# A change to a kernel

A Trainium2 kernel in raw Bass for eight cores. Each change is traced through the code before it is run; then its result is given, and at the end why.

## The inputs

From the reference program:

~~~python
kernel_name = 'mk_sandwich_d1_jaxref_1024_826f98'
def setup_inputs(seed: int = 0):
    np.random.seed(seed)
    _w = jnp.asarray
    def _L0_attn_setup():
        import math
        import jax, jax.numpy as jnp
        import numpy as np
        N_HEAD = 16
        STEP_DIM = 4
        def _make_mask(T):
            m = jnp.tril(jnp.ones((T, T), dtype=jnp.float32))
            cols = jnp.arange(T)
            keep_col = cols % STEP_DIM != STEP_DIM - 1
            return m * keep_col[None, :].astype(jnp.float32)
        key = jax.random.key(seed)
        ks = jax.random.split(key, 9)
        B, T, C = (2, 2048, 1024)
        s = 1.0 / math.sqrt(C)
        return {'x': jax.random.normal(ks[0], (B, T, C), dtype=jnp.float32), 'Wq': jax.random.normal(ks[1], (C, C), dtype=jnp.float32) * s, 'bq': jnp.zeros((C,), dtype=jnp.float32), 'Wk': jax.random.normal(ks[2], (C, C), dtype=jnp.float32) * s, 'bk': jnp.zeros((C,), dtype=jnp.float32), 'Wv': jax.random.normal(ks[3], (C, C), dtype=jnp.float32) * s, 'bv': jnp.zeros((C,), dtype=jnp.float32), 'Wp': jax.random.normal(ks[4], (C, C), dtype=jnp.float32) * s, 'bp': jnp.zeros((C,), dtype=jnp.float32)}
    _L0_attn_in = _L0_attn_setup()
    def _L0_ffn_setup():
        import jax, jax.numpy as jnp
        import numpy as np
        NUM_OPS, B, T, D = (8, 8, 512, 1024)
        key = jax.random.key(seed)
        k1, k2, k3, k4 = jax.random.split(key, 4)
        x = jax.random.normal(k1, (B, T, D), dtype=jnp.float32)
        W = jax.random.normal(k2, (NUM_OPS, D, D), dtype=jnp.float32) * 0.02
        b = jnp.zeros((NUM_OPS, D), dtype=jnp.float32)
        logits = 0.001 * jax.random.normal(k3, (NUM_OPS,), dtype=jnp.float32)
        u = jax.random.uniform(k4, (NUM_OPS,), dtype=jnp.float32, minval=1e-06, maxval=1.0 - 1e-06)
        return {'x': x, 'W': W, 'b': b, 'logits': logits, 'u': u}
    _L0_ffn_in = _L0_ffn_setup()
    _d = {
        "L0_attn_x": _L0_attn_in["x"],
        "L0_attn_Wq": _L0_attn_in["Wq"],
        "L0_attn_bq": _L0_attn_in["bq"],
        "L0_attn_Wk": _L0_attn_in["Wk"],
        "L0_attn_bk": _L0_attn_in["bk"],
        "L0_attn_Wv": _L0_attn_in["Wv"],
        "L0_attn_bv": _L0_attn_in["bv"],
        "L0_attn_Wp": _L0_attn_in["Wp"],
        "L0_attn_bp": _L0_attn_in["bp"],
        "L0_ffn_W": _L0_ffn_in["W"],
        "L0_ffn_b": _L0_ffn_in["b"],
        "L0_ffn_logits": _L0_ffn_in["logits"],
        "L0_ffn_u": _L0_ffn_in["u"],
    }
    _x0 = _d["L0_attn_x"]
    _d["L0_attn_x"] = jax.random.normal(jax.random.fold_in(jax.random.key(seed), 1), (4, 4096, 1024), dtype=_x0.dtype)
    del _x0
    return _d
~~~

## The kernel

This version passes the check below. Parts that the changes do not touch are left out, as marked.

~~~python
import numpy as np
import ml_dtypes
import concourse.bass as bass
import concourse.mybir as mybir
from concourse.bass_utils import run_bass_kernel_spmd
from concourse.bass_core_rust import IndirectOffsetOnAxis
F32 = mybir.dt.float32
BF16 = mybir.dt.bfloat16
I32 = mybir.dt.int32
AF = mybir.ActivationFunctionType
ALU = mybir.AluOpType
AX = mybir.AxisListType
B, T, C, H, D = 4, 4096, 1024, 16, 64
KT = 3072
TQ = 2048
NT = 4
# ... lines 17 to 26 left out
        key = 128 * j + np.arange(128)
# ... lines 28 to 42 left out
FIRST, LAST = [], []
for _t in range(NT):
    for _hp in range(8):
        FIRST.append(len(STEPS) // 2)
        STEPS += [(8 * _t + _hp, parts) for parts in steps_of(_t)]
        LAST.append(len(STEPS) // 2 - 1)
# ... lines 49 to 54 stand in the diff
def unit_us(u):
    return {"K": 1.32, "Q": 1.73, "V": 1.73, "N": 0.4, "C": 0.2, "O": 1.73, "F": 1.73}[u[0]]
def proj_units(n):
    q = [("Q", n, e) for e in range(8)]
    k0, k1 = [[("K", g, e) for e in range(8)] for g in (2 * n, 2 * n + 1)]
    v0, v1 = [[("V", g, sc, eh) for sc in range(3) for eh in range(2)] for g in (2 * n, 2 * n + 1)]
# ... lines 61 to 64 left out
def lead_units():
# ... lines 66 to 68 left out
    v = [("V", g, sc, eh) for g in (0, 1) for sc in range(3) for eh in range(2)]
# ... lines 70 to 74 left out
def post_units():
    o = [[("O", s, eh) for eh in range(2)] for s in range(16)]
    f = [[("F", s, eh) for eh in range(2)] for s in range(16)]
    mid = o[0] + o[1]
# ... lines 79 to 86 stand in the diff
    for u in units:
        n = 8 if u[0] in "KQVOF" else 1
        for c in range(n):
            here = out.setdefault(first + int(count * done / total), [])
            if here and here[-1][0] == u:
                here[-1] = (u, here[-1][1], c + 1)
            else:
                here.append((u, c, c + 1))
            done += unit_us(u) / n
    return out
def whole(u):
    return (u, 0, 8 if u[0] in "KQVOF" else 1)
def step_us(s):
    return sum(w for _, _, w, _ in STEPS[s][1]) / 512
def clock(fills):
    begin, end, now = [], {}, 0.0
    for m in range(NP):
        begin.append(now)
        wide = step_us(2 * m) + step_us(2 * m + 1)
        pe = 0.2 + 0.22 * wide
        for u, c0, c1 in fills.get(m, []):
            pe += unit_us(u) * (c1 - c0) / whole(u)[2]
            end[u] = now + pe
        pe += 0.1 + 0.44 * wide
        now += max(pe, 0.2 + 1.07 * wide)
    begin.append(now)
    return begin, end
# ... lines 114 to 122 left out
TILES = token_tiles()
Q_TILE = [6, 10, 20, 30]
KV_TILE = [0, 3, 14, 17, 24, 27, 34, 37]
def make_order():
    ln = {i: 5.0 + 2.7 * i for i in range(10)}
    lead, end, now = lead_units(), {}, 0.0
    for u in lead:
# ... lines 130 to 132 left out
        end[u] = now
    lead_us = now + 1.0
    ln = {i: x - lead_us for i, x in ln.items()}
    end = {u: x - lead_us for u, x in end.items()}
# ... lines 137 to 147 stand in the diff
    for t in (0, 1):
        q_free, kv_free = end["Q", t + 1, 7], end["V", 2 * t + 2, 2, 1]
        ln.update({Q_TILE[t + 2] + i: max(q_free - 4.0, ln[Q_TILE[t + 2] - 1] + 4.0) + 4.2 * i for i in range(4)})
        ln.update({KV_TILE[2 * t + 4] + i: max(kv_free - 4.0, ln[KV_TILE[2 * t + 4] - 1] + 4.0) + 4.2 * i for i in range(3)})
        ln.update({KV_TILE[2 * t + 5] + i: start[t + 1] - 2.0 + 5.0 * i for i in range(3)})
    pe, dve, act, pool, sp = [], [], [], [], []
    for i, u in enumerate(lead):
        if u[0] == "T":
            pe.append((-200.0 + i, "turnin", u[1]))
        else:
            pe.append((-200.0 + i, "unit", whole(u)))
    for m in range(NP):
        pe.append((m, "qk", m))
# ... lines 161 to 168 stand in the diff
            act.append((x + 0.1, "feature", u[1]))
        elif u[0] in "KQ":
            by_act = (u[1] // 2 if u[0] == "K" else u[1]) < 3
            (act if by_act else dve).append((x + 0.1, "evict", u))
        elif u[0] == "V":
            dve.append((x + 0.1, "evict", u))
        elif u[0] == "N":
            e4 = end[u[1], u[2], 4 * u[3] + 3]
# ... lines 177 to 179 left out
            if u[1:] in (("K", 3, 1), ("K", 5, 1), ("K", 7, 1), ("Q", 0, 1)):
                dve.append((x + 0.6, "bound", u[2] // 2))
        elif u[0] == "C":
            dve.append((x + 0.1, "cmax", u[1]))
# ... lines 184 to 212 stand in the diff
        x = ln[i]
        dve.append((x, "stats", i))
        if i < 10:
            act.append((x + 2.0, "rstd", i))
            dve.append((x + 3.3, "apply", i))
        else:
            act.append((x + 2.4, "rstd", i))
            dve.append((x + 4.3, "apply", i))
            sp.append((x + 5.3, "feature", i))
            if i + 3 < 40:
                sp.append((x + 5.4, "token", i + 3))
    sp.append((-400.0, "consts", 0))
    for i in range(10):
        sp.append((-399.0 + i, "token", i))
    sp.append((-393.5, "consts", 1))
    for i in range(3):
        sp.append((-250.0 + i, "token", 10 + i))
# ... lines 230 to 234 left out
    for m in range(NP):
        for a in range(2):
            x = begin[m] + 0.4 + 1.1 * a
            act.append((x, "exp", 2 * m + a))
            if masked(2 * m + a):
                pool.append((x + 1.1, "mask", 2 * m + a))
# ... lines 241 to 251 stand in the diff
    pool.append((end["V", 7, 2, 1] + 0.5, "bf", 0))
    sp.append((end["V", 7, 2, 1] + 0.5, "biases", 0))
    return [sorted(q, key=lambda item: item[0]) for q in (pe, dve, act, pool, sp)]
PE_Q, DVE_Q, ACT_Q, POOL_Q, SP_Q = make_order()
def numbers(queue, *kinds):
    out = {}
    for _, kind, key in queue:
        if kind in kinds:
            out[key] = len(out) + 1
    return out
UNITS = [part[0] for _, kind, part in PE_Q if kind == "unit" and part[1] == 0]
UNIT_N = {u: i + 1 for i, u in enumerate(UNITS)}
EVD_N = numbers(DVE_Q, "evict")
EVA_N = numbers(ACT_Q, "evict")
SQ_N = numbers(DVE_Q, "square")
SQUARES = list(SQ_N)
NORM_N = numbers(DVE_Q, "norm")
# ... lines 269 to 274 stand in the diff
    xkv_d = nc.dram_tensor("xkv", [KT, C], F32, kind="ExternalInput").ap()
    wq_d = nc.dram_tensor("wq", [C, C], F32, kind="ExternalInput").ap()
    wk_d = nc.dram_tensor("wk", [C, C], F32, kind="ExternalInput").ap()
# ... lines 278 to 287 left out
    out_d = nc.dram_tensor("out", [TQ, C], F32, kind="ExternalOutput").ap()
    zscr_d = nc.dram_tensor("zscr", [32, C], F32, kind="Internal").ap()
# ... lines 290 to 310 left out
    def over(name, shape, dt, home, skip=0):
        return nc.alloc_sbuf_tensor_at(name, shape, dt, offset=place[home] + skip)
    Ksb = sb("Ksb", [128, 8, 8, 384], BF16)
    Vsb = sb("Vsb", [128, 24, 1040], BF16)
    QY = sb("QY", [128, NT, 8, 512], BF16)
    wkb = sb("wkb", [128, 8, C], BF16)
    wqb = sb("wqb", [128, 8, C], BF16)
    wvb = sb("wvb", [128, 8, C], BF16)
# ... lines 319 to 321 left out
    yev = [sb(f"yev{i}", [65, C], F32) for i in range(2)]
    zb = sb("zb", [64, C], F32)
# ... lines 324 to 331 left out
    cst = sb("cst", [128, 2], F32)
# ... lines 333 to 343 left out
    zr = sb("zr", [128, 2, 8], F32)
    zi = sb("zi", [128, 2, 8], F32)
# ... lines 346 to 350 left out
    xs_in = [over(f"xin{i}", [128, C], F32, "Vsb", 18 * 2080 + 4096 * i) for i in range(3)]
    fmQ = over("fmQ", [128, 8, 512], BF16, "Ksb", 6 * 6144)
    xs_lead = xs_in + [over(f"xq{i}", [128, C], F32, "QY", 8192 + 4096 * i) for i in range(6)] + [over("xz", [128, C], F32, "zb")]
    tok = [over(f"tok{i}", [128, C], BF16, "Ksb", 6 * 6144 + 8192 + 2048 * i) for i in range(2)]
    wpb = over("wpb", [128, 8, C], BF16, "wqb")
    wfb = over("wfb", [128, 8, C], BF16, "wkb")
    bpb = over("bpb", [128, C], F32, "wvb")
    bfb = over("bfb", [128, C], F32, "wvb", 4096)
    zf = over("zf", [128, C], F32, "wvb", 8192)
    ff = over("ff", [128, C], F32, "wvb", 12288)
# ... lines 361 to 370 stand in the diff
    s_tok = [sem(f"s_tok{i}") for i in range(3)]
    s_turnin = sem("s_turnin")
    s_feat = sem("s_feat")
# ... lines 374 to 380 left out
    s_bf = sem("s_bf")
    s_bp = sem("s_bp")
# ... lines 383 to 392 left out
    s_unit = sem("s_unit")
# ... lines 394 to 403 left out
    s_exp = sem("s_exp")
    s_mask = sem("s_mask")
    s_pv = sem("s_pv")
    s_ycopy = sem("s_ycopy")
    s_zrow = [sem(f"s_zrow{i}") for i in range(2)]
    s_zinv = sem("s_zinv")
    s_zout = sem("s_zout")
    s_zback = sem("s_zback")
    s_ynorm = sem("s_ynorm")
    s_res = [sem(f"s_res{i}") for i in range(4)]
# ... lines 414 to 418 left out
    s_x1 = sem("s_x1")
# ... lines 420 to 423 left out
    s_ln3 = sem("s_ln3")
    s_turn = [sem(f"s_turn{i}") for i in range(2)]
    s_fadd = sem("s_fadd")
    s_fbn = sem("s_fbn")
    s_fstat = sem("s_fstat")
    s_flog = sem("s_flog")
# ... lines 430 to 435 stand in the diff
            return (s_eva, EVA_N[u]) if u in EVA_N else (s_evd, EVD_N[u])
        if u[0] == "N":
            return s_norm, NORM_N[u]
        if u[0] == "C":
            return s_cmax, u[1] + 1
        return (s_zadd, ZADD_N[u[1:]]) if u[0] == "O" else (s_fadd, FADD_N[u[1:]])
# ... lines 442 to 446 left out
    def turn_bank(i):
        return sps[i % 2][:, (i // 2) % 2, :].bitcast(BF16).rearrange("p (c f) -> p c f", c=8)
    def tensor_engine():
        PE = nc.tensor
        def wait_tiles(first, count):
            if first < 10:
                PE.wait_ge(s_feat, first + count)
            else:
                for i in (first + count - 2, first + count - 1):
                    PE.wait_ge(s_fm[i % 2], 16 * (i // 2 - 4))
        def turnin(i):
            PE.wait_ge(s_apply, i + 1)
            if i >= 4:
                PE.wait_ge(s_feat, i - 3)
            for c in range(8):
                mm = PE.transpose(turn_bank(i)[:, c, :], tok[i % 2][:, 128 * c:128 * c + 128], cbf[:, 160:288])
            mm.then_inc(s_turnin, 1)
        def unit(part):
# ... lines 465 to 467 left out
            if n > 2 and c0 == 0:
                free_sem, free_n = evicted(UNITS[n - 3])
                PE.wait_ge(free_sem, free_n)
            if u[0] == "K":
# ... lines 472 to 476 left out
                for c in range(c0, c1):
                    mm = PE.matmul(ps[:, 0:384], wkb[:, c, 128 * e:128 * e + 128], fm[g % 2][:, c, :],
                                   start=(c == 0), stop=(c == 7))
            elif u[0] == "Q":
# ... lines 481 to 483 left out
                for c in range(c0, c1):
                    if t == 0 and e == 0 and c % 4 == 0:
                        PE.wait_ge(s_w["wq", c // 4], 16)
                    mm = PE.matmul(ps[:], wqb[:, c, 128 * e:128 * e + 128], fmQ[:, c, :],
                                   start=(c == 0), stop=(c == 7))
            elif u[0] == "V":
                _, g, sc, eh = u
                for c in range(c0, c1):
                    if (g, sc, eh) == (0, 0, 0) and c % 4 == 0:
                        PE.wait_ge(s_w["wv", c // 4], 16)
                    mm = PE.matmul(ps[:], fm[g % 2][:, c, 128 * sc:128 * sc + 128],
                                   wvb[:, c, 512 * eh:512 * eh + 512], start=(c == 0), stop=(c == 7))
            elif u[0] == "N":
                w = 384 if u[1] == "K" else 512
                PE.wait_ge(s_sq, SQ_N[u])
                for j in range(4):
                    mm = PE.matmul(ps[32 * j:32 * j + 32, 0:w], cbf[:, 0:32], ksq[:, w * j:w * j + w],
                                   start=True, stop=True, tile_position=(0, 32 * j))
            elif u[0] == "C":
                PE.wait_ge(s_bnd, 4 * (u[1] + 1))
                mm = PE.matmul(ps[:, 0:8], cbf[:, 32:160], prodm[:], start=True, stop=True)
            elif u[0] == "O":
                _, s, eh = u
# ... lines 507 to 509 left out
                for c in range(c0, c1):
                    if s == 0 and eh == 0 and c % 4 == 0:
                        PE.wait_ge(s_w["wp", c // 4], 16)
                    mm = PE.matmul(ps[:], QY[:, t, c, 128 * j:128 * j + 128],
                                   wpb[:, c, 512 * eh:512 * eh + 512], start=(c == 0), stop=(c == 7))
            else:
                _, s, eh = u
                if eh == 0 and c0 == 0:
                    PE.wait_ge(s_turn[s % 2], 16 * (s // 2 + 1))
                for c in range(c0, c1):
                    if s == 0 and eh == 0:
                        PE.wait_ge(s_wf[c], 16)
                    mm = PE.matmul(ps[:], ln3T[s % 2][:, c, :],
# ... lines 523 to 525 left out
        def qk(m):
            for s in (2 * m, 2 * m + 1):
# ... lines 528 to 531 left out
                if s >= 2:
                    PE.wait_ge(s_exp, s - 1)
                for c, n0, w, off in parts:
# ... lines 535 to 537 left out
                    mm = PE.matmul(sps[s % 2][:, 1, off:off + w], Ksb[64:128, g, hp, kc:kc + 128],
                                   QY[64:128, t, hp, n0:n0 + w], start=True, stop=True, tile_position=(64, 0))
                mm.then_inc(s_qk, 1)
        def qk_ready(t):
            for u in (("K", 2 * t, 7), ("K", 2 * t + 1, 7), ("Q", t, 7)):
                ev_sem, ev_n = evicted(u)
                PE.wait_ge(ev_sem, ev_n)
        def pv(m):
            k, _ = STEPS[2 * m]
            t, hp = k // 8, k % 8
            if m == FIRST[k]:
                if hp == 0:
                    PE.wait_ge(s_evd, EVD_N["V", 2 * t + 1, 2, 1])
                if t == 3 and hp == 0:
                    PE.wait_ge(s_fixed, 4)
                if k > 0:
                    PE.wait_ge(s_ycopy, k)
            for s in (2 * m, 2 * m + 1):
                if masked(s):
                    PE.wait_ge(s_mask, MASK_N[s])
                else:
                    PE.wait_ge(s_exp, s + 1)
                _, parts = STEPS[s]
                for c, n0, w, off in parts:
                    first = s == 2 * FIRST[k]
                    final = s == 2 * LAST[k] + 1 and off + w == 428
                    for hd in range(2):
                        h = 2 * hp + hd
                        mm = PE.matmul(yab[0:65, 512 * hd + n0:512 * hd + n0 + w],
# ... lines 567 to 572 stand in the diff
                unit(key)
            elif kind == "turnin":
# ... lines 575 to 582 stand in the diff
            x, st = x_of(i), lnst[:, i % 2, :]
            if i < 10:
                V.wait_ge(s_lead[i], 16)
            else:
                V.wait_ge(s_tok[i % 3], 16 * ((i - 10) // 3 + 1))
            V.bn_stats(out=st[:, 0:6], in_=x[:, 0:512]).then_inc(s_bn, 1)
            V.bn_stats(out=st[:, 6:12], in_=x[:, 512:1024]).then_inc(s_bn, 1)
            V.wait_ge(s_bn, 2 * i + 2)
            V.bn_aggr(out=st[:, 12:14], in_=st[:, 0:12]).then_inc(s_stat, 1)
        def apply(i):
            st = lnst[:, i % 2, :]
# ... lines 594 to 598 left out
            V.tensor_scalar(out=tok[i % 2][:], in0=x_of(i)[:], scalar1=st[:, 12:13], scalar2=st[:, 15:16],
                            op0=ALU.subtract, op1=ALU.mult).then_inc(s_apply, 1)
        def evict(u):
            ps = pj[UNIT_N[u] % 2]
            V.wait_ge(s_unit, UNIT_N[u])
            if u[0] == "V":
                _, g, sc, eh = u
                if u == ("V", 0, 0, 0):
                    V.wait_ge(s_bv, 16)
                dst = Vsb[:, 3 * g + sc, :].rearrange("p (h c) -> p h c", c=65)[:, 8 * eh:8 * eh + 8, 0:64]
                V.tensor_tensor(out=dst, in0=ps[:].rearrange("p (h c) -> p h c", c=64),
                                in1=bvb[:, 512 * eh:512 * eh + 512].rearrange("p (h c) -> p h c", c=64),
                                op=ALU.add).then_inc(s_evd, 1)
            elif u[0] == "K":
                _, g, e = u
                V.tensor_scalar(out=Ksb[:, g, e, :], in0=ps[:, 0:384], scalar1=bkc[:, e:e + 1], scalar2=None,
                                op0=ALU.add).then_inc(s_evd, 1)
# ... lines 616 to 619 left out
        def square(u):
            _, what, n, half = u
            ev_sem, ev_n = evicted((what, n, 4 * half + 3))
# ... lines 623 to 631 left out
        def norm(u):
            _, what, n, half = u
# ... lines 634 to 650 left out
            V.tensor_scalar(out=cc[:], in0=pj[UNIT_N["C", n] % 2][:, 0:8], scalar1=1e-12, scalar2=None,
                            op0=ALU.max).then_inc(s_cmax, 1)
# ... lines 653 to 691 left out
        def zadd(key):
            s, eh = key
# ... lines 694 to 702 left out
        def zstat(s):
            st = zst[:, s % 2, :]
# ... lines 705 to 709 left out
        def x1(s):
            st, xt = zst[:, s % 2, :], xst[:, s % 2, :]
# ... lines 712 to 717 left out
            for eh in range(2):
                V.bn_stats(out=xt[:, 6 * eh:6 * eh + 6], in_=xr[s % 4][:, 512 * eh:512 * eh + 512]).then_inc(s_xbn, 1)
            V.wait_ge(s_xbn, 2 * s + 2)
            V.bn_aggr(out=xt[:, 12:14], in_=xt[:, 0:12]).then_inc(s_xstat, 1)
        def layer3(s):
            xt = xst[:, s % 2, :]
            V.wait_ge(s_xroot, s + 1)
            if s > 0:
                V.wait_ge(s_turn[(s - 1) % 2], 16 * ((s - 1) // 2 + 1))
            V.tensor_scalar(out=ln3[:], in0=xr[s % 4][:], scalar1=xt[:, 12:13], scalar2=xt[:, 15:16],
                            op0=ALU.subtract, op1=ALU.mult).then_inc(s_ln3, 1)
        def fadd(key):
            s, eh = key
            u = ("F", s, eh)
            if u == ("F", 0, 0):
                V.wait_ge(s_bf, 16)
            V.wait_ge(s_unit, UNIT_N[u])
            if s > 0:
                V.wait_ge(s_fin, 2 * s - 1)
            V.tensor_tensor(out=ff[:, 512 * eh:512 * eh + 512], in0=pj[UNIT_N[u] % 2][:],
                            in1=bfb[:, 512 * eh:512 * eh + 512], op=ALU.add).then_inc(s_fadd, 1)
        def fstat(s):
            st = fst[:, s % 2, :]
            for eh in range(2):
                V.wait_ge(s_fadd, FADD_N[s, eh])
                V.bn_stats(out=st[:, 6 * eh:6 * eh + 6], in_=ff[:, 512 * eh:512 * eh + 512]).then_inc(s_fbn, 1)
            V.wait_ge(s_fbn, 2 * s + 2)
            V.bn_aggr(out=st[:, 12:14], in_=st[:, 0:12]).then_inc(s_fstat, 1)
        def final(s):
            st, x = fst[:, s % 2, :], xr[s % 4]
            V.wait_ge(s_froot, s + 1)
            V.scalar_tensor_tensor(out=x[:], in0=ff[:], scalar=st[:, 15:16], in1=x[:],
                                   op0=ALU.mult, op1=ALU.add).then_inc(s_fin, 1)
            V.scalar_tensor_tensor(out=sml[:, s % 4, 1:2], in0=st[:, 12:13], scalar=st[:, 15:16],
                                   in1=sml[:, s % 4, 0:1], op0=ALU.mult, op1=ALU.add).then_inc(s_fin, 1)
# ... lines 753 to 758 stand in the diff
                V.memset(cst[:, 1:2], -LOG8).then_inc(s_fixed, 1)
                V.memset(Vsb[:, 0:18, :].rearrange("p t (h c) -> p (t h) c", c=65)[:, :, 64:65],
                         1.0).then_inc(s_fixed, 1)
# ... lines 762 to 794 left out
            elif kind == "x1":
                x1(key)
            elif kind == "ln3":
                layer3(key)
            elif kind == "fadd":
# ... lines 800 to 807 stand in the diff
            st = lnst[:, i % 2, :]
            A.wait_ge(s_stat, i + 1)
            A.activation(out=st[:, 14:15], in_=st[:, 13:14], func=AF.Ln, bias=cst[:, 0:1],
                         scale=1.0).then_inc(s_logv, 1)
            A.wait_ge(s_logv, i + 1)
            A.activation(out=st[:, 15:16], in_=st[:, 14:15], func=AF.Exp, scale=-0.5).then_inc(s_rstd, 1)
        def feature(i):
            A.wait_ge(s_turnin, i + 1)
            A.activation(out=fm_view(i), in_=turn_bank(i), func=AF.Copy).then_inc(s_feat, 1)
        def zroot(s):
            st = zst[:, s % 2, :]
            A.wait_ge(s_zstat, s + 1)
            A.activation(out=st[:, 14:15], in_=st[:, 13:14], func=AF.Ln, bias=cst[:, 0:1],
                         scale=1.0).then_inc(s_zlog, 1)
            A.wait_ge(s_zlog, s + 1)
            A.activation(out=st[:, 15:16], in_=st[:, 14:15], func=AF.Exp, scale=-0.5).then_inc(s_zroot, 1)
        def x1root(s):
            st = xst[:, s % 2, :]
            A.wait_ge(s_xstat, s + 1)
            A.activation(out=st[:, 14:15], in_=st[:, 13:14], func=AF.Ln, bias=cst[:, 0:1],
                         scale=1.0).then_inc(s_xlog, 1)
            A.wait_ge(s_xlog, s + 1)
            A.activation(out=st[:, 15:16], in_=st[:, 14:15], func=AF.Exp, scale=-0.5).then_inc(s_xroot, 1)
        def froot(s):
            st = fst[:, s % 2, :]
            A.wait_ge(s_fstat, s + 1)
            A.activation(out=st[:, 14:15], in_=st[:, 13:14], func=AF.Ln, bias=cst[:, 0:1],
                         scale=1.0).then_inc(s_flog, 1)
            A.wait_ge(s_flog, s + 1)
            A.activation(out=st[:, 15:16], in_=st[:, 14:15], func=AF.Exp, scale=-0.5).then_inc(s_froot, 1)
        def evict(u):
            ps = pj[UNIT_N[u] % 2]
            if u == ("K", 0, 0):
                A.wait_ge(s_const, 48)
            A.wait_ge(s_unit, UNIT_N[u])
            if u[0] == "K":
                _, g, e = u
                A.activation(out=Ksb[:, g, e, :], in_=ps[:, 0:384], func=AF.Identity,
                             bias=bkc[:, e:e + 1], scale=1.0).then_inc(s_eva, 1)
            else:
                _, t, e = u
                A.activation(out=QY[:, t, e, :], in_=ps[:], func=AF.Identity,
                             bias=bqc[:, e:e + 1], scale=1.0).then_inc(s_eva, 1)
        def croot(n):
            A.wait_ge(s_cmax, n + 1)
            A.activation(out=cc[:], in_=cc[:], func=AF.Ln).then_inc(s_clog, 1)
            A.wait_ge(s_clog, n + 1)
            A.activation(out=cc[:], in_=cc[:], func=AF.Exp, scale=0.5, bias=cst[:, 1:2]).then_inc(s_croot, 1)
        def exp(s):
            k, parts = STEPS[s]
            wide = sum(w for _, _, w, _ in parts)
            if s == 2 * FIRST[k] and k % 8 == 0:
                A.wait_ge(s_negc, k // 8 + 1)
            A.wait_ge(s_qk, s + 1)
            if s >= 4:
# ... lines 863 to 868 stand in the diff
                A.activation(out=gt[:, 0:1], in_=cst[:, 0:1], func=AF.Ln).then_inc(s_warm, 1)
            elif kind == "feature":
                feature(key)
            elif kind == "gumbel":
                A.wait_ge(s_lu, 16)
                A.wait_ge(s_warm, 1)
                A.activation(out=gt[:, 0:8], in_=lub[:, 8:16], func=AF.Ln).then_inc(s_gum, 1)
                A.wait_ge(s_gum, 1)
                A.activation(out=gt[:, 8:16], in_=gt[:, 0:8], func=AF.Ln, scale=-1.0).then_inc(s_gum, 1)
# ... lines 878 to 883 left out
            elif kind == "exp":
                exp(key)
            elif kind == "zroot":
# ... lines 887 to 894 stand in the diff
            G.dma_start(out=dst[:, :, 512 * h:512 * h + 512],
                        in_=src[:, 512 * h:512 * h + 512].rearrange("(c p) f -> p c f", p=128)
                        ).then_inc(s_w[name, h], 16)
        def mask(s):
            k, parts = STEPS[s]
            G.wait_ge(s_exp, s + 1)
            for i, (c, _, _, off) in enumerate(parts):
                j = c - 6 * (k // 8)
                view = Pr[:, s % 4, :, off:off + BAND]
                op = G.tensor_tensor(out=view, in0=view, in1=mk[:, j:j + 1, :].broadcast_to([128, 2, BAND]),
                                     op=ALU.mult)
            op.then_inc(s_mask, 1)
        def load_rows(name, dst, src, h):
# ... lines 908 to 913 stand in the diff
                load("wk", wkb, wk_d, 1)
                G.wait_ge(s_w["wk", 1], 16)
                load_rows("wq", wqb, wq_d, 0)
                load_rows("wq", wqb, wq_d, 1)
                G.wait_ge(s_w["wq", 0], 16)
                load_rows("wv", wvb, wv_d, 0)
                load_rows("wv", wvb, wv_d, 1)
                G.dma_start(out=mk[:].rearrange("p j f -> p (j f)"), in_=mk_d).then_inc(s_mk, 16)
# ... lines 922 to 927 stand in the diff
                load_rows("wp", wpb, wp_d, 1)
            elif kind == "wf":
                G.wait_ge(s_sel, 8)
                G.wait_ge(s_unit, UNIT_N["K", 7, 7])
                for c in range(8):
                    G.indirect_dma_start(out=wfb[:, c, :], out_offset=None, in_=wf_d,
                                         in_offset=IndirectOffsetOnAxis(gcol[:, c:c + 1], 0)
                                         ).then_inc(s_wf[c], 16)
            else:
                G.wait_ge(s_unit, UNIT_N["V", 7, 2, 1])
                G.indirect_dma_start(out=bfb[:], out_offset=None, in_=bf_d,
                                     in_offset=IndirectOffsetOnAxis(gidx[:, 0:1], 0)).then_inc(s_bf, 16)
    def sync_engine():
        S = nc.sync
        def token(i):
            what, row, _, _ = TILES[i]
            src = xkv_d if what == "kv" else xq_d
            if i < 10:
                if i == 3:
                    S.wait_ge(s_lead[0], 16)
                if i == 6:
                    S.wait_ge(s_w["wk", 1], 16)
                S.dma_start(out=x_of(i)[:], in_=src[row:row + 128, :]).then_inc(s_lead[i], 16)
            else:
                if i == 10:
                    S.wait_ge(s_w["wq", 1], 16)
                S.wait_ge(s_apply, i - 2 if i >= 13 else i % 3 + 1)
                S.dma_start(out=x_of(i)[:], in_=src[row:row + 128, :]).then_inc(s_tok[i % 3], 16)
        def feature(i):
            what, row, slot, _ = TILES[i]
            S.wait_ge(s_apply, i + 1)
            if what == "q" and row >= 512:
                S.wait_ge(s_unit, UNIT_N["Q", row // 512 - 1, 7])
            if what == "kv" and row >= 768:
                S.wait_ge(s_unit, UNIT_N["V", row // 384 - 2, 2, 1])
            S.dma_start(out=fm_view(i), in_=tok[i % 2][:], transpose=True).then_inc(s_fm[i % 2], 16)
        for _, kind, key in SP_Q:
            if kind == "token":
                token(key)
            elif kind == "consts" and key == 0:
                S.dma_start(out=cbf[:], in_=cbf_c).then_inc(s_cbf, 16)
            elif kind == "consts":
                S.dma_start(out=lub[:], in_=lu_d[0].partition_broadcast(128)).then_inc(s_lu, 16)
                S.dma_start(out=cfs[:], in_=cf_c).then_inc(s_const, 16)
                S.dma_start(out=bqc[:], in_=bq_d).then_inc(s_const, 16)
                S.dma_start(out=bkc[:], in_=bk_d).then_inc(s_const, 16)
                S.dma_start(out=bvb[:], in_=bv_d[0].partition_broadcast(128)).then_inc(s_bv, 16)
            elif kind == "feature":
                feature(key)
            elif kind == "zrow":
                S.wait_ge(s_ycopy, key + 1)
                S.dma_start(out=zr[:, key % 2, :], in_=yev[key % 2][64:65, :]).then_inc(s_zrow[key % 2], 16)
            elif kind == "zout":
                S.wait_ge(s_zinv, key + 1)
                S.dma_start(out=zscr_d[key].rearrange("(p f) -> p f", p=128),
                            in_=zi[:, key % 2, :]).then_inc(s_zout, 16)
            elif kind == "zback":
                S.wait_ge(s_zout, 16 * (key + 1))
                if key > 0:
                    S.wait_ge(s_ynorm, 2 * key)
                S.dma_start(out=zb[:], in_=zscr_d[key].partition_broadcast(64)).then_inc(s_zback, 16)
            elif kind == "biases":
                S.wait_ge(s_unit, UNIT_N["V", 7, 2, 1])
                S.dma_start(out=bpb[:], in_=bp_d[0].partition_broadcast(128)).then_inc(s_bp, 16)
            elif kind == "resid":
                if key == 0:
                    S.wait_ge(s_unit, UNIT_N["V", 7, 2, 1])
                if key >= 4:
# ... lines 996 to 1010 stand in the diff
    pool_engine()
    sync_engine()
    return nc
# ... lines 1014 to 1041 left out
    for core in range(8):
# ... lines 1043 to 1054 left out
    for core in range(8):
# ... lines 1056 to 1058 left out
~~~

## The check

Each version is built for the chip and then run in the instruction-level simulator with its race detector on. The run must end, and the outputs must be finite and agree with the reference within bounds. A version can fail by a data race, a semaphore race, a deadlock, NaN or inf, wrong values, a read of memory that it has not written, or a refusal by the build. The simulator fills memory that was never written with NaN and refuses most reads of bytes that still belong to an earlier tile.

## Change 1, to the kernel above

~~~diff
--- before.py
+++ after.py
@@ -49,6 +49,7 @@
 NP = len(STEPS) // 2
 BASE = [FIRST[8 * t] for t in range(NT)]
 COUNT = [LAST[8 * t + 7] + 1 - FIRST[8 * t] for t in range(NT)]
+TAIL = [12, 13, 14, 15]
 def masked(s):
     k, parts = STEPS[s]
     return parts[0][0] >= 6 * (k // 8)
@@ -79,8 +80,7 @@
     for s in range(2, 12):
         mid += o[s] + f[s - 2]
     mid += f[10] + f[11]
-    end = o[12] + o[13] + o[14] + f[12] + o[15] + f[13] + f[14] + f[15]
-    return mid, end
+    return mid
 def spread(units, first, count):
     total = sum(unit_us(u) for u in units)
     out, done = {}, 0.0
@@ -137,11 +137,9 @@
     fills = {}
     for t in range(3):
         fills.update(spread(proj_units(t + 1), BASE[t], COUNT[t] * 0.94))
-    mid, last = post_units()
-    fills.update(spread(mid, BASE[3] + 1, COUNT[3] * 0.98))
+    fills.update(spread(post_units(), BASE[3] + 1, COUNT[3] * 0.98))
     begin, fill_end = clock(fills)
     end.update(fill_end)
-    end.update({u: begin[NP] + 17.0 + 2 * i for i, u in enumerate(last)})
     start = [begin[BASE[t]] for t in range(NT)] + [begin[NP]]
     ln.update({10 + i: end["Q", 0, 7] - 2.0 + 4.0 * i for i in range(4)})
     ln.update({14 + i: end["V", 1, 1, 1] + 4.0 * i for i in range(6)})
@@ -161,8 +159,9 @@
         for i, u in enumerate(fills.get(m, [])):
             pe.append((m + 0.1 + 0.01 * i, "unit", u))
         pe.append((m + 1.5, "pv", m))
-    for i, u in enumerate(last):
-        pe.append((NP + 2.0 + i, "unit", whole(u)))
+    for i, s in enumerate(TAIL):
+        pe.append((NP + 2.0 + 0.1 * i, "tailo", s))
+        pe.append((NP + 3.0 + 0.1 * i, "tailf", s))
     squared = z_free = f_free = -200.0
     for u, x in end.items():
         if u[0] == "T":
@@ -184,29 +183,27 @@
             act.append((x + 0.6, "croot", u[1]))
             dve.append((x + 1.4, "negc", u[1]))
         elif u[0] == "O":
-            late = 1.0 if x < start[4] else 0.4
             x = max(x, z_free)
             dve.append((x + 0.2, "zadd", u[1:]))
             if u[2] == 1:
-                z_free = x + 1.2 + 5.6 * late
+                z_free = x + 1.2 + 5.6
                 dve.append((x + 1.2, "zstat", u[1]))
-                act.append((x + 1.2 + 4.0 * late, "zroot", u[1]))
-                dve.append((x + 1.2 + 5.5 * late, "x1", u[1]))
-                act.append((x + 1.2 + 10.0 * late, "x1root", u[1]))
-                dve.append((x + 1.2 + 11.5 * late, "ln3", u[1]))
-                sp.append((x + 1.2 + 12.5 * late, "turn", u[1]))
+                act.append((x + 1.2 + 4.0, "zroot", u[1]))
+                dve.append((x + 1.2 + 5.5, "x1", u[1]))
+                act.append((x + 1.2 + 10.0, "x1root", u[1]))
+                dve.append((x + 1.2 + 11.5, "ln3", u[1]))
+                sp.append((x + 1.2 + 12.5, "turn", u[1]))
         elif u[0] == "F":
-            late = 1.0 if x < start[4] else 0.4
             x = max(x, f_free)
             dve.append((x + 0.2, "fadd", u[1:]))
             if u[2] == 1:
-                f_free = x + 1.2 + 6.1 * late
+                f_free = x + 1.2 + 6.1
                 dve.append((x + 1.2, "fstat", u[1]))
-                act.append((x + 1.2 + 4.0 * late, "froot", u[1]))
-                dve.append((x + 1.2 + 6.0 * late, "final", u[1]))
-                sp.append((x + 1.2 + 9.0 * late, "store", u[1]))
+                act.append((x + 1.2 + 4.0, "froot", u[1]))
+                dve.append((x + 1.2 + 6.0, "final", u[1]))
+                sp.append((x + 1.2 + 9.0, "store", u[1]))
                 if u[1] + 4 < 16:
-                    sp.append((x + 1.2 + 12.0 * late, "resid", u[1] + 4))
+                    sp.append((x + 1.2 + 12.0, "resid", u[1] + 4))
     for s in range(4):
         sp.append((start[3] - 1.0 + 0.01 * s, "resid", s))
     for i in range(40):
@@ -241,11 +238,27 @@
     for k in range(32):
         x = begin[LAST[k] + 2] if LAST[k] + 2 <= NP else begin[NP] + 1.0
         dve.append((x, "ycopy", k))
-        sp.append((x + 1.4, "zrow", k))
+        by = sp if k < 31 else act
+        by.append((x + 1.4, "zrow", k))
         dve.append((x + 4.2, "zinv", k))
-        sp.append((x + 4.6, "zout", k))
-        sp.append((x + 7.6, "zback", k))
+        by.append((x + 4.6, "zout", k))
+        by.append((x + 7.6, "zback", k))
         dve.append((x + 13.5, "ynorm", k))
+    at = begin[NP] + 16.0
+    z_at, x_at, f_at, last_at = [0.0, 1.4, 5.2, 9.0], [2.8, 6.6, 10.4, 12.8], [15.2, 18.6, 22.0, 26.0], [17.4, 21.0, 24.5, 28.3]
+    for j, s in enumerate(TAIL):
+        dve.append((at + z_at[j], "tailz", s))
+        act.append((at + z_at[j] + 1.4, "tailzroot", s))
+        dve.append((at + x_at[j], "tailx", s))
+        act.append((at + x_at[j] + 2.4, "tailln", s))
+        sp.append((at + x_at[j] + 4.5, "turn", s))
+        dve.append((at + f_at[j], "tailfs", s))
+        act.append((at + f_at[j] + 1.4, "tailfroot", s))
+        dve.append((at + last_at[j], "taillast", s))
+        act.append((at + last_at[j] + 0.6, "tailout", s))
+        sp.append((at + last_at[j] + 1.2, "tailstore", s))
+    for i in range(3):
+        pool.append((begin[FIRST[30]] + 1.0 + 9.0 * i, "biasrow", i))
     pool.append((-400.0, "weights", 0))
     pool.append((end["Q", 3, 7] + 0.5, "wp", 0))
     pool.append((end["K", 7, 7] + 0.5, "wf", 0))
@@ -269,6 +282,7 @@
 MASK_N = numbers(POOL_Q, "mask")
 ZADD_N = numbers(DVE_Q, "zadd")
 FADD_N = numbers(DVE_Q, "fadd")
+BROWS = 16
 def build_nc():
     nc = bass.Bass("TRN2", target_bir_lowering=False, dynamic_dma_scratch_size=2048)
     xq_d = nc.dram_tensor("xq", [TQ, C], F32, kind="ExternalInput").ap()
@@ -361,10 +375,17 @@
     xr = [over(f"xr{i}", [128, C], F32, "fmA", 4096 * i) for i in range(3)] + [over("xr3", [128, C], F32, "ksq")]
     ln3 = over("ln3", [128, C], BF16, "bvb")
     ln3T = [over("ln3Ta", [128, 8, 128], BF16, "bvb", 2048), ln3Tb]
+    brow = [over(f"brow{i}", [128, C], BF16, "QY", 2048 * i) for i in range(2)]
+    bsel = over("bsel", [128, 128], BF16, "QY", 4096)
+    tst = over("tst", [128, 4, 64], F32, "QY", 4608)
+    brest = [over(f"brest{i}", [128, C], F32, "QY", 8192 + 4096 * i) for i in range(2)]
+    ln3t = [ln3, over("ln3t", [128, C], BF16, "wvb", 8192)]
     fm = [fmA, fmB, fmQ]
     sps = [nc.alloc_psum_tensor(f"sps{i}", [128, 2, 512], F32) for i in range(2)]
     yab = nc.alloc_psum_tensor("yab", [128, 1024], F32)
-    pj = [nc.alloc_psum_tensor(f"pj{i}", [128, 512], F32) for i in range(2)]
+    pjs = nc.alloc_psum_tensor("pj", [128, 2, 512], F32)
+    pj = [pjs[:, i, :] for i in range(2)]
+    tail_ps = [pjs[:], sps[0][:], sps[1][:], yab[:].rearrange("p (a f) -> p a f", a=2)]
     def sem(name):
         return nc.alloc_semaphore(name=name)
     s_lead = [sem(f"s_lead{i}") for i in range(10)]
@@ -430,6 +451,25 @@
     s_froot = sem("s_froot")
     s_fin = sem("s_fin")
     s_done = sem("s_done")
+    s_brow = sem("s_brow")
+    s_ot = sem("s_ot")
+    s_ft = sem("s_ft")
+    s_tzbn = sem("s_tzbn")
+    s_tzst = sem("s_tzst")
+    s_tzlog = sem("s_tzlog")
+    s_tzroot = sem("s_tzroot")
+    s_tx = sem("s_tx")
+    s_txbn = sem("s_txbn")
+    s_txst = sem("s_txst")
+    s_txlog = sem("s_txlog")
+    s_txroot = sem("s_txroot")
+    s_tln = sem("s_tln")
+    s_tfbn = sem("s_tfbn")
+    s_tfst = sem("s_tfst")
+    s_tflog = sem("s_tflog")
+    s_tfroot = sem("s_tfroot")
+    s_tfin = sem("s_tfin")
+    s_tdone = sem("s_tdone")
     s_out = [sem(f"s_out{i}") for i in range(4)]
     def evicted(u):
         if u[0] in "KQV":
@@ -567,6 +607,48 @@
                                        Vsb[:, c, 65 * h:65 * h + 65], Pr[:, s % 4, hd, off:off + w],
                                        start=first, stop=final)
             mm.then_inc(s_pv, 1)
+        def tail_begin(s, eh):
+            bank = tail_ps[s - 12][:, eh, :]
+            PE.matmul(bank, bsel[:], brow[0][:, 512 * eh:512 * eh + 512], start=True, stop=False)
+            for c in range(7):
+                PE.matmul(bank, QY[:, 3, c, 128 * (s - 12):128 * (s - 11)],
+                          wpb[:, c, 512 * eh:512 * eh + 512], start=False, stop=False)
+        def tail_end(s, eh):
+            PE.matmul(tail_ps[s - 12][:, eh, :], QY[:, 3, 7, 128 * (s - 12):128 * (s - 11)],
+                      wpb[:, 7, 512 * eh:512 * eh + 512], start=False, stop=True).then_inc(s_ot, 1)
+        def tail_o(s):
+            if s == 12:
+                PE.wait_ge(s_brow, BROWS)
+                PE.wait_ge(s_ynorm, 62)
+                for u in UNITS[-2:]:
+                    ev_sem, ev_n = evicted(u)
+                    PE.wait_ge(ev_sem, ev_n)
+            if s == 13:
+                PE.wait_ge(s_exp, 2 * NP - 1)
+            if s == 14:
+                PE.wait_ge(s_exp, 2 * NP)
+            if s == 15:
+                PE.wait_ge(s_ycopy, 32)
+            tail_begin(s, 0)
+            if s < 15:
+                tail_begin(s, 1)
+            else:
+                PE.wait_ge(s_ynorm, 64)
+                for r in (12, 13, 14):
+                    tail_end(r, 0)
+                    tail_end(r, 1)
+                tail_end(15, 0)
+                tail_begin(15, 1)
+                tail_end(15, 1)
+        def tail_f(s):
+            PE.wait_ge(s_turn[s % 2], 16 * (s // 2 + 1))
+            for eh in range(2):
+                bank = tail_ps[s - 12][:, eh, :]
+                PE.matmul(bank, bsel[:], brow[1][:, 512 * eh:512 * eh + 512], start=True, stop=False)
+                for c in range(8):
+                    mm = PE.matmul(bank, ln3T[s % 2][:, c, :], wfb[:, c, 512 * eh:512 * eh + 512],
+                                   start=False, stop=(c == 7))
+                mm.then_inc(s_ft, 1)
         PE.wait_ge(s_cbf, 16)
         for _, kind, key in PE_Q:
             if kind == "unit":
@@ -575,8 +657,12 @@
                 turnin(key)
             elif kind == "qk":
                 qk(key)
-            else:
+            elif kind == "pv":
                 pv(key)
+            elif kind == "tailo":
+                tail_o(key)
+            else:
+                tail_f(key)
     def vector_engine():
         V = nc.vector
         def stats(i):
@@ -753,6 +839,43 @@
             V.wait_ge(s_fin, 2 * s + 2)
             V.tensor_scalar(out=x[:], in0=x[:], scalar1=sml[:, s % 4, 1:2], scalar2=None,
                             op0=ALU.subtract).then_inc(s_done, 1)
+        def tail_z(s):
+            j = s - 12
+            for eh in range(2):
+                V.wait_ge(s_ot, 2 * j + eh + 1)
+                V.bn_stats(out=tst[:, j, 6 * eh:6 * eh + 6], in_=tail_ps[j][:, eh, :]).then_inc(s_tzbn, 1)
+            V.wait_ge(s_tzbn, 2 * j + 2)
+            V.bn_aggr(out=tst[:, j, 12:14], in_=tst[:, j, 0:12]).then_inc(s_tzst, 1)
+        def tail_x(s):
+            j = s - 12
+            x, st = xr[s % 4][:].rearrange("p (a f) -> p a f", a=2), tst[:, j, :]
+            V.wait_ge(s_tzroot, j + 1)
+            V.wait_ge(s_res[s % 4], 16 * (s // 4 + 1))
+            V.scalar_tensor_tensor(out=x, in0=tail_ps[j], scalar=st[:, 15:16], in1=x,
+                                   op0=ALU.mult, op1=ALU.add).then_inc(s_tx, 1)
+            V.tensor_tensor(out=st[:, 48:49], in0=st[:, 12:13], in1=st[:, 15:16], op=ALU.mult).then_inc(s_tx, 1)
+            V.wait_ge(s_tx, 2 * j + 1)
+            for eh in range(2):
+                V.bn_stats(out=st[:, 16 + 6 * eh:22 + 6 * eh], in_=x[:, eh, :]).then_inc(s_txbn, 1)
+            V.wait_ge(s_txbn, 2 * j + 2)
+            V.bn_aggr(out=st[:, 28:30], in_=st[:, 16:28]).then_inc(s_txst, 1)
+            V.wait_ge(s_txst, 2 * j + 1)
+            V.tensor_scalar(out=st[:, 49:50], in0=st[:, 28:29], scalar1=-1.0, scalar2=None,
+                            op0=ALU.mult).then_inc(s_txst, 1)
+        def tail_fs(s):
+            j = s - 12
+            for eh in range(2):
+                V.wait_ge(s_ft, 2 * j + eh + 1)
+                V.bn_stats(out=tst[:, j, 32 + 6 * eh:38 + 6 * eh], in_=tail_ps[j][:, eh, :]).then_inc(s_tfbn, 1)
+            V.wait_ge(s_tfbn, 2 * j + 2)
+            V.bn_aggr(out=tst[:, j, 44:46], in_=tst[:, j, 32:44]).then_inc(s_tfst, 1)
+        def tail_last(s):
+            j, x = s - 12, xr[s % 4]
+            V.wait_ge(s_tfroot, 3 * j + 1)
+            for eh in range(2):
+                half = x[:, 512 * eh:512 * eh + 512]
+                V.scalar_tensor_tensor(out=half, in0=tail_ps[j][:, eh, :], scalar=tst[:, j, 47:48], in1=half,
+                                       op0=ALU.mult, op1=ALU.add).then_inc(s_tfin, 1)
         for _, kind, key in DVE_Q:
             if kind == "fixed":
                 V.memset(cst[:, 0:1], EPS).then_inc(s_fixed, 1)
@@ -800,8 +923,16 @@
                 fadd(key)
             elif kind == "fstat":
                 fstat(key)
-            else:
+            elif kind == "final":
                 final(key)
+            elif kind == "tailz":
+                tail_z(key)
+            elif kind == "tailx":
+                tail_x(key)
+            elif kind == "tailfs":
+                tail_fs(key)
+            else:
+                tail_last(key)
     def scalar_engine():
         A = nc.scalar
         def rstd(i):
@@ -863,6 +994,50 @@
                 A.wait_ge(s_pv, s // 2 - 1)
             A.activation(out=Pr[:, s % 4, :, 0:wide], in_=sps[s % 2][:, :, 0:wide], func=AF.Exp,
                          bias=negc[:, k:k + 1], scale=0.125).then_inc(s_exp, 1)
+        def tail_zroot(s):
+            st = tst[:, s - 12, :]
+            A.wait_ge(s_tzst, s - 11)
+            A.activation(out=st[:, 14:15], in_=st[:, 13:14], func=AF.Ln, bias=cst[:, 0:1],
+                         scale=1.0).then_inc(s_tzlog, 1)
+            A.wait_ge(s_tzlog, s - 11)
+            A.activation(out=st[:, 15:16], in_=st[:, 14:15], func=AF.Exp, scale=-0.5).then_inc(s_tzroot, 1)
+        def tail_ln(s):
+            j, st = s - 12, tst[:, s - 12, :]
+            A.wait_ge(s_txst, 2 * j + 2)
+            A.activation(out=st[:, 30:31], in_=st[:, 29:30], func=AF.Ln, bias=cst[:, 0:1],
+                         scale=1.0).then_inc(s_txlog, 1)
+            A.wait_ge(s_txlog, j + 1)
+            A.activation(out=st[:, 31:32], in_=st[:, 30:31], func=AF.Exp, scale=-0.5).then_inc(s_txroot, 1)
+            A.wait_ge(s_txroot, 2 * j + 1)
+            A.activation(out=st[:, 50:51], in_=st[:, 49:50], func=AF.Identity,
+                         scale=st[:, 31:32]).then_inc(s_txroot, 1)
+            if s == 13:
+                A.wait_ge(s_x1, 23)
+            else:
+                A.wait_ge(s_turn[(s - 2) % 2 if s > 12 else 1], 16 * (6 if s == 12 else (s - 2) // 2 + 1))
+            A.wait_ge(s_txroot, 2 * j + 2)
+            A.activation(out=ln3t[s % 2][:], in_=xr[s % 4][:], func=AF.Identity, bias=st[:, 50:51],
+                         scale=st[:, 31:32]).then_inc(s_tln, 1)
+        def tail_froot(s):
+            j, st = s - 12, tst[:, s - 12, :]
+            A.wait_ge(s_tfst, j + 1)
+            A.activation(out=st[:, 46:47], in_=st[:, 45:46], func=AF.Ln, bias=cst[:, 0:1],
+                         scale=1.0).then_inc(s_tflog, 1)
+            A.wait_ge(s_tflog, j + 1)
+            A.activation(out=st[:, 47:48], in_=st[:, 46:47], func=AF.Exp, scale=-0.5).then_inc(s_tfroot, 1)
+            A.wait_ge(s_tfroot, 3 * j + 1)
+            A.activation(out=st[:, 51:52], in_=st[:, 44:45], func=AF.Identity, bias=st[:, 48:49],
+                         scale=st[:, 47:48]).then_inc(s_tfroot, 1)
+            A.wait_ge(s_tfroot, 3 * j + 2)
+            A.activation(out=st[:, 52:53], in_=st[:, 51:52], func=AF.Identity, scale=-1.0).then_inc(s_tfroot, 1)
+        def tail_out(s):
+            j, x = s - 12, xr[s % 4]
+            A.wait_ge(s_tfroot, 3 * j + 3)
+            for eh in range(2):
+                half = x[:, 512 * eh:512 * eh + 512]
+                A.wait_ge(s_tfin, 2 * j + eh + 1)
+                A.activation(out=half, in_=half, func=AF.Identity, bias=tst[:, j, 52:53],
+                             scale=1.0).then_inc(s_tdone, 1)
         for _, kind, key in ACT_Q:
             if kind == "warm":
                 A.wait_ge(s_fixed, 2)
@@ -887,8 +1062,27 @@
                 zroot(key)
             elif kind == "x1root":
                 x1root(key)
-            else:
+            elif kind == "froot":
                 froot(key)
+            elif kind == "zrow":
+                A.wait_ge(s_ycopy, key + 1)
+                A.dma_start(out=zr[:, key % 2, :], in_=yev[key % 2][64:65, :]).then_inc(s_zrow[key % 2], 16)
+            elif kind == "zout":
+                A.wait_ge(s_zinv, key + 1)
+                A.dma_start(out=zscr_d[key].rearrange("(p f) -> p f", p=128),
+                            in_=zi[:, key % 2, :]).then_inc(s_zout, 16)
+            elif kind == "zback":
+                A.wait_ge(s_zout, 16 * (key + 1))
+                A.wait_ge(s_ynorm, 2 * key)
+                A.dma_start(out=zb[:], in_=zscr_d[key].partition_broadcast(64)).then_inc(s_zback, 16)
+            elif kind == "tailzroot":
+                tail_zroot(key)
+            elif kind == "tailln":
+                tail_ln(key)
+            elif kind == "tailfroot":
+                tail_froot(key)
+            else:
+                tail_out(key)
     def pool_engine():
         G = nc.gpsimd
         def load(name, dst, src, h):
@@ -908,6 +1102,31 @@
             G.dma_start(out=dst[:, 4 * h:4 * h + 4, :],
                         in_=src[512 * h:512 * h + 512, :].rearrange("(c p) f -> p c f", p=128)
                         ).then_inc(s_w[name, h], 16)
+        def bias_row(i):
+            n, b, row, rest = 6 * i, (bpb, bfb)[i], brow[i], brest[i]
+            G.wait_ge((s_bp, s_bf)[i], 16)
+            if i == 0:
+                G.wait_ge(s_unit, UNIT_N["O", 7, 1])
+            else:
+                G.wait_ge(s_brow, 6)
+            G.tensor_copy(out=row[:], in_=b[:]).then_inc(s_brow, 1)
+            G.wait_ge(s_brow, n + 1)
+            G.tensor_tensor(out=rest[:], in0=b[:], in1=row[:], op=ALU.subtract).then_inc(s_brow, 1)
+            G.wait_ge(s_brow, n + 2)
+            G.tensor_copy(out=row[32:64, :], in_=rest[32:64, :]).then_inc(s_brow, 1)
+            G.wait_ge(s_brow, n + 3)
+            G.tensor_copy(out=row[64:128, :], in_=rest[64:128, :]).then_inc(s_brow, 1)
+            G.wait_ge(s_brow, n + 4)
+            G.tensor_tensor(out=rest[64:128, :], in0=rest[64:128, :], in1=row[64:128, :],
+                            op=ALU.subtract).then_inc(s_brow, 1)
+            G.wait_ge(s_brow, n + 5)
+            G.tensor_copy(out=row[64:128, :], in_=rest[64:128, :]).then_inc(s_brow, 1)
+        def bias_select():
+            G.wait_ge(s_brow, 12)
+            G.memset(bsel[:], 0.0).then_inc(s_brow, 1)
+            for i, p in enumerate((0, 32, 64)):
+                G.wait_ge(s_brow, 13 + i)
+                G.memset(bsel[p:p + 1, :], 1.0).then_inc(s_brow, 1)
         for _, kind, key in POOL_Q:
             if kind == "weights":
                 load("wk", wkb, wk_d, 0)
@@ -922,6 +1141,11 @@
                 G.wait_ge(s_mk, 16)
             elif kind == "mask":
                 mask(key)
+            elif kind == "biasrow":
+                if key < 2:
+                    bias_row(key)
+                else:
+                    bias_select()
             elif kind == "wp":
                 G.wait_ge(s_unit, UNIT_N["Q", 3, 7])
                 load_rows("wp", wpb, wp_d, 0)
@@ -996,15 +1220,26 @@
                     S.wait_ge(s_out[key % 4], 16 * (key // 4))
                 S.dma_start(out=xr[key % 4][:], in_=xq_d[128 * key:128 * key + 128, :]).then_inc(s_res[key % 4], 16)
             elif kind == "turn":
-                S.wait_ge(s_ln3, key + 1)
-                if key >= 2:
+                if key < 12:
+                    S.wait_ge(s_ln3, key + 1)
+                else:
+                    S.wait_ge(s_tln, key - 11)
+                if key >= 14:
+                    S.wait_ge(s_ft, 2 * (key - 13))
+                elif key >= 2:
                     S.wait_ge(s_unit, UNIT_N["F", key - 2, 1])
-                S.dma_start(out=ln3T[key % 2][:], in_=ln3[:], transpose=True).then_inc(s_turn[key % 2], 16)
+                staged = ln3 if key < 12 else ln3t[key % 2]
+                S.dma_start(out=ln3T[key % 2][:], in_=staged[:], transpose=True).then_inc(s_turn[key % 2], 16)
+            elif kind == "tailstore":
+                for eh in range(2):
+                    S.wait_ge(s_tdone, 2 * (key - 12) + eh + 1)
+                    S.dma_start(out=out_d[128 * key:128 * key + 128, 512 * eh:512 * eh + 512],
+                                in_=xr[key % 4][:, 512 * eh:512 * eh + 512]).then_inc(s_out[key % 4], 16)
             else:
                 S.wait_ge(s_done, key + 1)
                 S.dma_start(out=out_d[128 * key:128 * key + 128, :], in_=xr[key % 4][:]).then_inc(s_out[key % 4], 16)
         for i in range(4):
-            S.wait_ge(s_out[i], 64)
+            S.wait_ge(s_out[i], 80)
     tensor_engine()
     vector_engine()
     scalar_engine()
~~~

### Trace

1. Hunks in order.
- `TAIL`, `post_units`, fills: O and F units 12 to 15 leave `UNITS`; `tailo` and `tailf` join the PE queue.
- `late` is dropped: sort times only.
- `zrow`, `zout`, `zback` of k=31 move to ScalarE (`s_zrow[1]`, `s_zout`, `s_zback`); tail and `biasrow` items are queued; `BROWS = 16`.
- `brow`, `bsel`, `tst`, `brest` over `QY`; `ln3t[1]` over `wvb`+8192; `pj` becomes one two-bank tensor; `tail_ps`.
- 19 semaphores.
- PE `tail_o`, `tail_f`; VectorE and ScalarE tail stages; GpSimd `bias_row`, `bias_select`.
- SP `turn`, `tailstore`, final wait 80.

2. Overlays on `QY`, 8192 bytes per t. `brow` takes 0..4096, `bsel` 4096..4352, `tst` 4608..5632, all in t=0. `brest` takes 8192..16384, t=1. Can a reader of t=0 or t=1 still be running? With four row blocks per t, the last is ("O",7,1), and `G.wait_ge(s_unit, UNIT_N["O", 7, 1])` precedes the first write. The Trainium skill, page "TensorE: Matmul & The Clock Gate", states that matmuls start and end in program order, so earlier `qk` and O reads are covered. `tst` is first written after `s_ot`, behind `s_brow` 16. ("O",7,1) is unit 26 of 48 in t=3, ahead of `FIRST[30]` at three quarters, so the masks are not blocked for ever.

3. `s_brow`: i=0 gives 1..6, i=1 waits 6 and gives 7..12, `bias_select` gives 13..16, equal to `BROWS`. Each GpSimd instruction waits for the one before. `row[:]`, `rest[:]` and `bsel[:]` are written whole before any partial read. All operands are SBUF. Rows 0, 32 and 64 hold the high, middle and low parts, and `bsel` sums exactly those; the biases are zero in these inputs as well.

4. PSUM. `sps` 4 banks, `yab` 2, `pjs` 2: still 8. Hand-over to the tail:
- s=12, `pjs`: waits `evicted` for `UNITS[-2:]`, ("F",11,0) and ("F",11,1), the two `fadd` reads.
- s=13, `sps[0]`: `s_exp` 2NP−1 is step 2NP−2, even, the last reader.
- s=14, `sps[1]`: `s_exp` 2NP.
- s=15, `yab`: `s_ycopy` 32.
Do the interleaved groups clear each other's bits? The Trainium skill, page "PSUM — Partial Sum Buffer", says a first matmul clears only its own bank. Each (s, eh) has its own bank and opens with `start=True`, so the seven open groups are independent. `s_ot` comes as 1,2 / 3,4 / 5,6 / 7,8, matching `2 * j + eh + 1`. `tail_z(15)` at eh=0 reads one bank of `yab` while PE fills the other.

5. `QY[:, 3, c]`. `zback` waits `s_ynorm` 2·key, so two increments per k. 62 covers k≤30, that is c=0..6; 64 precedes every c=7 matmul. The body of `ynorm` is left out.

6. `tail_f(s)` overwrites banks that `tail_z` and `tail_x` read. It waits `s_turn` 112, 112, 128, 128 for s=12..15. Turn s waits `s_tln`, which follows `s_txst` 2j+2, which follows `V.wait_ge(s_tx, 2 * j + 1)`. The reads are over by then.

7. Staging.
- `ln3` at s=12 waits `s_turn[1]` 96, turn 11; at s=14 `s_turn[0]` 112, turn 12.
- `ln3t[1]` lies on `zf`. At s=13 it waits `s_x1` 23; the increments of `s_x1` are left out. At s=15 it waits `s_turn[1]` 112, turn 13.
- `ln3T`: turns 12 and 13 wait F10 and F11; turn 14 waits `s_ft` 2, turn 15 `s_ft` 4.
Can a later turn meet an earlier wait? Turn 14 needs `s_tln` 3 and `s_ft` 2, both issued after the 112 waits of ScalarE and PE. Turn 13 needs `s_tln` 2, after the wait for 96. All transposes stay on SP, one stream.

8. `tst` columns, writer before reader: 0:12, 12:14, 14, 15 (z); 48; 16:28, 28:30, 49, 30, 31, 50 (x); 32:44, 44:46, 46, 47, 51, 52 (f). Each read has its writer under the name `tst`. `s_txst` and `s_txroot` count two per j, `s_tfroot` three, as the waits assume. Column 48 increments `s_tx` to 2j+2 and is read by `tail_froot`. For j=0..2 the next `tail_x` waits 2j+3, and x15 (12.8) precedes fs12 (15.2). For j=3 the value 8 has no direct wait. After that write VectorE runs bn_stats, `wait_ge(s_txbn, 8)` and many more instructions before `s_tfst` reaches 4, which ScalarE waits for. This link holds.

9. `xr`. Residuals 12..15 are still queued from F8..F11 and bring `s_res` to 64, the value `tail_x` waits for. `tail_last` overwrites x after `s_tfroot`, behind `s_ft`, the turn and the read in `tail_ln`. `tail_out` waits `s_tfin` per half, `tailstore` waits `s_tdone` per half; halves are disjoint bytes. `s_out[i]`: three stores give 48, two halves add 32, total 80. The residual's wait for 48 passes on SP before either half is issued.

10. `s_zout` now has two issuers. Could zout 31 fill SP's wait for 496 in zback 30? zout 31 waits `s_zinv` 32. Head pair 31 has 18 unmasked chunks, about nine pairs of 2.3 µs if each is a full step (`steps_of` is left out), so `ynorm` 30 at x+13.5 sorts before `zinv` 31 on VectorE. `ynorm` 30 consumes `zb`, the output of zback 30; its wait line is left out. The increment therefore follows SP's wait. zback 31 waits 512 and `s_ynorm` 62, which orders `zscr_d[31]` and `zb`.

11. Queue order, offsets from `at`.
- VectorE: z12, z13, x12, z14, x13, z15, x14, x15, fs12, last12, fs13.
- ScalarE: zroot12, zroot13, ln12, zroot14, ln13, zroot15, ln14, ln15, froot12, out12.
- SP: turns at 7.3, 11.1, 14.9, 17.3, first store 18.6.
`ynorm` 31 sorts at begin[NP]+14.5, before z12 at +16, and feeds the PE wait for 64. Of the `tail_f` items turn 14 needs only `tail_f(12)`, which needs turn 12. Every wait points to an item earlier in its producer's queue, so no cycle forms.

12. Operands and values. Each VectorE instruction has at most one PSUM input. The two-bank read in `tail_x` steps along the free dimension of one partition. Scale and bias pointers are fp32 columns. x holds x+z·rz, and layer norm ignores the missing shift. Column 50 is −mean·rstd. Column 52 is −(mf·rf + mz·rz), the quantity that `final` subtracts.

13. Weighing. No fault certain on any schedule was found, and no count disagrees. The riskiest new accesses are the ScalarE read of `tst[:, 3, 48]`, closed by `A.wait_ge(s_tfst, j + 1)`, and the write of `ln3t[1]` over `zf`, closed by `A.wait_ge(s_x1, 23)`. A data race would be the likeliest surprise. The version is expected to pass.

Verdict before the run: it passes the check (chance of passing: 77 in 100).

### Result

The version failed with a data race.

~~~text
RaceCondition: Serialization hazard (Pool instruction with Q7 core 0 writing SBUF partitions 64-79 then Pool instruction with Q7 core 4 writing SBUF partitions 64-79): the earlier instruction is Pool instruction #218 and engine Pool is only synchronized with Pool instructions through #217 when the current instruction issues; two Q7 cores both reading, or both writing, the same 16 SBUF partitions at the same time can corrupt data and hang the Pool engine (seen on trn2 hardware). Make the Pool engine wait for the earlier instruction's completion before it issues the current one.
Earlier instruction:
I-8833 :  PL Memset out=[dt.bfloat16@bsel_109_set+8192:[[128, 1], [1, 128]]] mode=Const constant=16256  update:S[s_brow]++1
Current instruction:
I-8835 :  PL TensorTensor out=[dt.bfloat16@Pr_49_set+2048:[[4096, 128], [512, 2], [1, 86]]] in=[dt.bfloat16@Pr_49_set+2048:[[4096, 128], [512, 2], [1, 86]], dt.bfloat16@mk_sb_57_set:[[516, 128], [0, 2], [1, 86]]] op=AluOpType.mult  update:S[s_mask]++1
~~~

## Trying a fix

The Memset on `bsel`, #218, is the last of `bias_select`: `p = 64`, starting at partition 64, so its Q7 core 0 writes partitions 64-79. The next Pool instruction, the multiply of `mask` on `Pr`, starts at partition 0, so its core 4 writes the same partitions. `G.wait_ge(s_brow, 13 + i)` reaches 15 at i=2, which covers #217 only; the 16th increment is waited for by the tensor engine, not by Pool. Step 3 orders instructions inside the helpers but not what follows them. The new `G.memset(bsel[p:p + 1, :], 1.0)` set it off. A repair needs a Pool wait for count 16 before any mask. `bias_row` likewise ends on `row[64:128, :]` unwaited; likely no mask is queued behind it here, but its end gets the same wait.

~~~diff
--- before.py
+++ after.py
@@ -1122,4 +1122,5 @@
             G.wait_ge(s_brow, n + 5)
             G.tensor_copy(out=row[64:128, :], in_=rest[64:128, :]).then_inc(s_brow, 1)
+            G.wait_ge(s_brow, n + 6)
         def bias_select():
             G.wait_ge(s_brow, 12)
@@ -1128,4 +1129,5 @@
                 G.wait_ge(s_brow, 13 + i)
                 G.memset(bsel[p:p + 1, :], 1.0).then_inc(s_brow, 1)
+            G.wait_ge(s_brow, BROWS)
         for _, kind, key in POOL_Q:
             if kind == "weights":
~~~

Pool now waits for 6, 12 and 16, each reached by its own preceding instructions, so every offset write is finished before a mask can issue. No increment is added, so `BROWS` stays 16, and no new deadlock arises because only Pool raises `s_brow`. The remaining risk is a fault in the tail stages that run after these masks, such as the write over `zf` or the two issuers of `s_zout`; their printed counts agree. Chance of passing: 83 in 100.

The patched version passed the check.

The run passed and confirms the wait for `BROWS` as a cure: Pool's own last memset completes before any later `mask` issues; a chip was not tried. The `n + 6` hunk was not run alone, and that no mask sorts between the `biasrow` items is a guess at left-out lines. If so, that hunk adds nothing, since the helpers' own first waits are for 6 and 12. Any overlap of a `mask` with the last write of a helper is given up.

## Why change 1 failed

The rule comes from the message: two Q7 cores may not write, or read, the same 16 partitions at once, even in different tensors. Cores count from the operand's start partition, so a start other than 0 shifts the map. Before the change, consecutive masks spanned all 128 partitions, so each core kept its own.

Consecutive Pool instructions are no barrier between cores. The message reports corruption and hangs on trn2.

The trace in hindsight. Step 3 says "Each GpSimd instruction waits for the one before." That holds inside `bias_row` and `bias_select`, not for the Pool queue past them. No step visited the instruction after the last memset, and step 11 lists the queues of VectorE, ScalarE and SP but not Pool's.

The printed code shows the gap. The `biasrow` items are sorted into `POOL_Q` among `mask` items, `mask` waits only on `s_exp`, and in the failing version `BROWS` is waited for only in `tail_o`. Some of the new instructions start at partitions 32 and 64, while `mask` covers all 128.

Step 13, "No fault certain on any schedule was found", falls with step 3. The two accesses that step 13 calls riskiest, `tst[:, 3, 48]` and `ln3t[1]`, stand unchanged in the patched version, which settles nothing about the chip.

To carry over. When operands of two GpSimd compute instructions start at different partitions, work out which Q7 core takes which 16 partitions in each. Where two different cores would both read, or both write, the same 16, check that Pool waits for the earlier instruction's completion before it issues the later one, even when the two touch different tensors.
